# Macaron transformer block with ternary gated feed-forwards around causal grouped-query attention

A Trainium2 kernel in raw Bass, and a series of changes to it. Each change is traced through the code, then its result is given.

The kernel runs a ternary-weight gated feed-forward, causal grouped-query attention and a second feed-forward over eight chunks of 512 tokens, with `x` kept on chip. In attention each engine walks the same steps, sequence `b` and key group `g`, with `n = 4 * b + g`. The Tensor engine forms scores, outputs and transposes in PSUM, the Scalar engine copies and exponentiates, the Vector engine does row maxima, layer norm and normalisation, and Pool masks, adds outputs and finishes the norm. The sync queue moves queries and keys through DRAM scratch, and row maxima directly, into doubled buffers. Counting semaphores alone order the engines; `PV` and `MT` share PSUM bank 5, and `TR` and `MI` share banks 6 and 7.

## The inputs

The reference program's inputs, by name, type and shape:

~~~text
L0_attn_x: float32 [16, 256, 256]
L0_attn_Wq: float32 [16, 256, 16]
L0_attn_bq: float32 [16, 16]
L0_attn_Wk: float32 [4, 256, 16]
L0_attn_bk: float32 [4, 16]
L0_attn_Wv: float32 [4, 256, 16]
L0_attn_bv: float32 [4, 16]
L0_ffn_W_up: float32 [1024, 256]
L0_ffn_W_gate: float32 [1024, 256]
L0_ffn_W_down: float32 [256, 1024]
~~~

## The kernel

This version passes the check below. Parts that the changes do not touch are left out, as marked.

~~~python
from contextlib import ExitStack
import concourse.bass as bass
from concourse import mybir
P = 128
ALU = mybir.AluOpType
ACT = mybir.ActivationFunctionType
AXX = mybir.AxisListType.X
F32 = mybir.dt.float32
F16 = mybir.dt.float16
U32 = mybir.dt.uint32
I32 = mybir.dt.int32
RMAX = bass.bass_isa.ReduceOp.max
LN_EPS = 1e-5
QUANT_EPS = 1e-8
MASKED = -1e30
QK_BOUND = 2048.0
MAX_UNIT = 4096.0
EXPONENT_BITS = 0x7F800000
RSQRT_GUESS = 0x5F3759DF
RSTD_STEPS = 12
def macaron_block(nc, x_in, Wq, bq, Wk, bk, Wv, bv, W_up, W_gate, W_down, out):
    NB, S, D = x_in.shape
    H, _, DH = Wq.shape
    G = Wk.shape[0]
    HPG = H // G
    F = W_up.shape[0]
    ND = D // P
    NE = F // P
    TC = 512
    TT = TC // P
    NC = NB * S // TC
    BC = TC // S
    QT = S // P
    NT = NC * TT
    HH = H // 2
    VW = 32
# ... lines 37 to 39 left out
    q_scr = nc.dram_tensor("q_scratch", (2, 2, H, DH, TC), F16)
    k_scr = nc.dram_tensor("k_scratch", (2, 2, G, DH, TC), F16)
    with ExitStack() as ctx:
        def sb(name, shape, dt=F32):
            return ctx.enter_context(nc.sbuf_tensor(name, shape, dt))
        def sem(name):
            return ctx.enter_context(nc.semaphore(name))
# ... lines 47 to 103 left out
        bank = [ctx.enter_context(nc.psum_tensor(f"bank{i}", [P, 512], F32)) for i in range(8)]
        bank16 = [b[:, :].bitcast(F16) for b in bank]
        U, GT, ACC, TR = bank[0:2], bank[2:4], bank[4:6], bank[6:8]
        SM, ST, PV, MI = bank[0:2], bank[2:5], bank[5], bank[6:8]
        MT = PV[:, S:2 * S]
        ld_w = [sem(f"ld_w{m}") for m in range(3)]
        ld_x0, ld_x1, ld_xr = sem("ld_x0"), sem("ld_x1"), sem("ld_xr")
        ld_attn = sem("ld_attn")
        const_ready = sem("const_ready")
        pool_self = sem("pool_self")
        abs_ready = sem("abs_ready")
        wsum_ready = sem("wsum_ready")
        dve_self = sem("dve_self")
        tern_ready = sem("tern_ready")
        wtr_ready = sem("wtr_ready")
        wT_ready = sem("wT_ready")
        most_ready = sem("most_ready")
        bound_ready = sem("bound_ready")
        attn_w_ready = sem("attn_w_ready")
        ln_stats, ln_mv, ln_rstd = sem("ln_stats"), sem("ln_mv"), sem("ln_rstd")
        xn_ready = sem("xn_ready")
        xn_centred = sem("xn_centred")
        tr_ready = sem("tr_ready")
        xh_ready, xl_ready = sem("xh_ready"), sem("xl_ready")
        u_ready, g_ready = sem("u_ready"), sem("g_ready")
        silu_ready, hid_ready = sem("silu_ready"), sem("hid_ready")
        hh_ready, hl_ready = sem("hh_ready"), sem("hl_ready")
        acc_ready, res_done = sem("acc_ready"), sem("res_done")
        xT_ready = sem("xT_ready")
        qkv_ready = sem("qkv_ready")
        qkv_hi, qkv_lo = sem("qkv_hi"), sem("qkv_lo")
        vT_ready, vtr_ready, val_ready = sem("vT_ready"), sem("vtr_ready"), sem("val_ready")
        scr_written = sem("scr_written")
        st_loaded = [sem(f"st_loaded{n}") for n in range(2)]
        sm_ready, sm_done = sem("sm_ready"), sem("sm_done")
        mxT_ready, mx_ready, mxlo_ready = sem("mxT_ready"), sem("mx_ready"), sem("mxlo_ready")
        mx_loaded = [sem(f"mx_loaded{n}") for n in range(2)]
        st_ready, exp_done, prob_ready = sem("st_ready"), sem("exp_done"), sem("prob_ready")
        pv_ready, oT_ready = sem("pv_ready"), sem("oT_ready")
        otr_ready, rec_ready, onorm_ready = sem("otr_ready"), sem("rec_ready"), sem("onorm_ready")
        xadd_done = sem("xadd_done")
        out_done = sem("out_done")
        dve_passed, pe_passed, pool_passed = sem("dve_passed"), sem("pe_passed"), sem("pool_passed")
        N_SCR, N_ST = 4, 12
        NG = NB * G
        block = ctx.enter_context(nc.Block())
        @block.sync
        def _(sp):
# ... lines 152 to 173 left out
            def write_scratch(c, par):
                sp.wait_ge(qkv_lo, 3 * c + 3)
                for part, k_part, q_part in ((0, k_hi, q_hi), (1, k_lo, q_lo)):
                    sp.dma_start(k_scr[par, part].rearrange("g d t -> (g d) t"),
                                 k_part[G * DH:P, :]).then_inc(scr_written, 16)
                    sp.dma_start(q_scr[par, part].rearrange("(m h) d t -> (h d) m t", m=2),
                                 q_part[:, :, :]).then_inc(scr_written, 16)
            def read_scratch(c, par):
                sp.wait_ge(scr_written, 16 * N_SCR * (c + 1))
                for n, (q_part, k_part) in enumerate(((0, 0), (1, 0), (0, 1), (1, 1))):
                    rows = slice(n * DH, (n + 1) * DH)
                    for dst, scr, part in ((k_mx, k_scr, k_part), (k_st, k_scr, k_part), (q_st, q_scr, q_part)):
                        sp.dma_start(dst[rows, par, :, :],
                                     scr[par, part].rearrange("h d t -> d h t")).then_inc(st_loaded[par], 16)
            def load_max(b, k, half):
                par, seq = k // 2 % 2, k % 2
                sp.wait_ge(mxlo_ready, 2 * b + half + 1)
                heads, cols = slice(half * HH, (half + 1) * HH), slice(seq * S, (seq + 1) * S)
                sp.dma_start(q_st[64:65, par, heads, cols], mx_hi[:, half, :]).then_inc(mx_loaded[half], 16)
                sp.dma_start(q_st[65:66, par, heads, cols], mx_lo[:, half, :]).then_inc(mx_loaded[half], 16)
            def attention_pair(pair, last):
                c0 = 2 * pair
                for k in range(4):
                    b, odd = 2 * c0 + k, k % 2
                    c, par = c0 + k // 2, k // 2
                    for g in range(G):
                        if g in (0, 2) and not (last and k == 3):
                            load_max(b + 1, k + 1, g // 2)
                        if odd and g == 1 and not last:
                            write_scratch(c + 2, par)
                        if odd and g == 2 and not last:
                            sp.wait_ge(st_ready, 3 * G * (b + 1))
                            read_scratch(c + 2, par)
            sp.wait_ge(const_ready, 3)
            write_scratch(0, 0)
            read_scratch(0, 0)
            write_scratch(1, 1)
            read_scratch(1, 1)
            load_max(0, 0, 0)
            load_max(0, 0, 1)
            with sp.Fori(0, NC // 2 - 1) as i:
                attention_pair(i, False)
            attention_pair(NC // 2 - 1, True)
            for c in range(NC):
                sp.wait_ge(res_done, 2 + NT + TT * (c + 1))
                sp.dma_start(out_dram[:, TT * c:TT * (c + 1), :],
# ... lines 220 to 222 left out
        def _(pool):
            steps = [0]
            def step(ins):
                steps[0] += 1
                ins.then_inc(pool_self, 1)
                pool.wait_ge(pool_self, steps[0])
# ... lines 229 to 244 left out
            pool.wait_ge(const_ready, 3)
            pool.memset(o_norm[:, :, :], 0.0).then_inc(xadd_done, 2)
            pool.wait_ge(xadd_done, 2)
            pool.wait_ge(most_ready, 1)
            pool.partition_all_reduce(qk_bound[:, :], qk_most[:, :], P, RMAX).then_inc(bound_ready, 1)
            def causal(n, par):
                pool.wait_ge(exp_done, 3 * n + 3)
                pool.sem_inc(pool_passed)
                early = prob[:, par, 0:2, :].rearrange("p i (h q) -> p (i h) q", q=S)[:, :, 0:P]
                late = prob[:, par, 2, :].rearrange("p (h q) -> p h q", q=P)
                pool.affine_select(out=early, in_=early, compare_op=ALU.is_ge, fill=0.0, base=0,
                                   pattern=[[0, HPG], [1, P]], channel_multiplier=-1)
                pool.affine_select(out=late, in_=late, compare_op=ALU.is_ge, fill=0.0, base=0,
                                   pattern=[[0, HPG], [1, P]], channel_multiplier=-1).then_inc(prob_ready, 1)
            def max_rest(b, half):
                pool.wait_ge(mx_ready, 2 * b + half + 1)
                if not isinstance(b, int) or b > 0:
                    pool.wait_ge(mx_loaded[half], 32 * b)
                pool.tensor_tensor(mx_lo[:, half, :], mx_32[:, half, :], mx_hi[:, half, :],
                                   ALU.subtract).then_inc(mxlo_ready, 1)
            def attention_pair(pair, last):
                c0 = 2 * pair
                for k in range(4):
                    b, odd = 2 * c0 + k, k % 2
                    for g in range(G):
                        end = last and k == 3
                        if g in (0, 2) and not end:
                            max_rest(b + 1, g // 2)
                        if not odd and g == 2 and not last:
                            scale_chunk(NC + c0 + k // 2 + 2)
                        if not (end and g >= 2):
                            causal(4 * b + g + 2, g % 2)
                        if not odd and g == 1 and not last:
                            centre_chunk(NC + c0 + k // 2 + 2, TT * (c0 + k // 2 + 2))
                        if odd and g == 2:
                            add_outputs(b - 1)
                    if odd:
                        add_outputs(b)
            def add_outputs(b):
                for qt in range(QT):
                    pool.wait_ge(onorm_ready, 2 * b + qt + 3)
                    tile = x[:, 2 * b + qt, :]
                    pool.tensor_tensor(tile, tile, o_norm[:, qt, :], ALU.add).then_inc(xadd_done, 1)
            def centre_chunk(q, t0):
                pool.wait_ge(ln_mv, q + 1)
                pool.wait_ge(tr_ready, 2 * q)
                pool.tensor_tensor(xn[:, :, :], x[:, bass.ds(t0, TT), :], mv[:, :, 0:1].to_broadcast([P, TT, D]),
                                   ALU.subtract).then_inc(xn_centred, 1)
            def scale_chunk(q):
                pool.wait_ge(ln_rstd, RSTD_STEPS * (q + 1))
                pool.wait_ge(xn_centred, q - NC - 1)
                pool.tensor_tensor(xn[:, :, :], xn[:, :, :], rstd[:, :].unsqueeze(2).to_broadcast([P, TT, D]),
                                   ALU.mult).then_inc(xn_ready, 1)
            max_rest(0, 0)
            max_rest(0, 1)
            causal(0, 0)
            causal(1, 1)
            with pool.Fori(0, NC // 2 - 1) as i:
                attention_pair(i, False)
            attention_pair(NC // 2 - 1, True)
        @block.scalar
        def _(act):
            def abs_sum(m):
                act.wait_ge(ld_w[m], 16)
                if m:
                    act.wait_ge(abs_ready, m)
                act.activation(w_abs, w_raw[:, m, :], ACT.Abs, accum_out=w_sum[:, m:m + 1]).then_inc(abs_ready, 1)
            def copy_weights(m):
                dst = (wT_up[:, :, :], wT_gate[:, :, :],
                       wT_down[:, :, :].rearrange("p (a n) d -> p a (n d)", a=2))[m]
                for t in range(2):
                    act.wait_ge(wtr_ready, 2 * m + t + 1)
                    act.activation(dst[:, t, :], bank16[2 * m + t], ACT.Copy).then_inc(wT_ready, 1)
            def x_high(n, q, par):
                for d in range(ND):
                    act.wait_ge(tr_ready, 2 * q + d + 1)
                    act.activation(xh[:, par, d, :], TR[d][:, :], ACT.Copy).then_inc(xh_ready, 1)
            def feed_forward(ph):
                def chunk(c, par, nxt):
                    for e in range(NE):
# ... lines 325 to 330 left out
                        act.wait_ge(hid_ready, s + 1)
                        act.activation(hh[:, par, e, :], hid[:, e % 2, :], ACT.Copy).then_inc(hh_ready, 1)
                        if nxt and e == 5:
                            x_high(NC * ph + c + 1, 2 * NC * ph + c + 1, 1 - par)
# ... lines 335 to 344 left out
                chunk(NC - 1, 1, False)
            def xT_copy(c):
                for d in range(ND):
                    act.wait_ge(tr_ready, 2 * (NC + c) + d + 1)
                    act.activation(xT[:, d, :], MI[d][:, :], ACT.Copy).then_inc(xT_ready, 1)
            def project_high(c):
                act.wait_ge(qkv_ready, 3 * c + 1)
                act.activation(vT[:, :], MI[0][0:G * DH, :], ACT.Identity, bias=bkv_col[0:G * DH, :]).then_inc(vT_ready, 1)
                if not (isinstance(c, int) and c == 0):
                    act.wait_ge(scr_written, 16 * N_SCR * c)
                act.activation(k_hi[G * DH:P, :], MI[0][G * DH:P, :], ACT.Identity,
                               bias=bkv_col[G * DH:P, :]).then_inc(qkv_hi, 1)
            def query_high(c, m):
                act.wait_ge(qkv_ready, 3 * c + m + 2)
                act.activation(q_hi[:, m, :], MI[1 - m][:, :], ACT.Identity,
                               bias=bq_col[:, m:m + 1]).then_inc(qkv_hi, 1)
            def val_copy(c, par):
                act.wait_ge(vtr_ready, c + 1)
                act.activation(val[:, par, :, :, 0:DH],
                               MI[1][:, 0:TT * G * DH].rearrange("p (t g d) -> p t g d", t=TT, g=G),
                               ACT.Copy).then_inc(val_ready, 1)
            def max_copy(b, half):
                act.wait_ge(mxT_ready, 2 * b + half + 1)
                if not (isinstance(b, int) and b == 0):
                    act.wait_ge(mx_loaded[half], 32 * b)
                act.activation(mx_hi[:, half, :], MT[0:HH, :], ACT.Copy, scale=-1.0 / MAX_UNIT)
                act.activation(mx_32[:, half, :], MT[0:HH, :], ACT.Copy,
                               scale=-1.0 / MAX_UNIT).then_inc(mx_ready, 1)
            def exps(n, par):
                for i in range(3):
                    act.wait_ge(st_ready, 3 * n + i + 1)
                    act.activation(prob[:, par, i, :], ST[i][:, :], ACT.Exp,
                                   scale=qk_scale[:, 4:5]).then_inc(exp_done, 1)
            def attention_pair(pair, last):
                c0 = 2 * pair
                for k in range(4):
                    b, odd = 2 * c0 + k, k % 2
                    c, par = c0 + k // 2, k // 2
                    for g in range(G):
                        n, end = 4 * b + g, last and k == 3
                        act.wait_ge(pv_ready, n + 1)
                        if g in (0, 2) and not end:
                            max_copy(b + 1, g // 2)
                        act.activation(oT[:, odd, g, :], PV[:, 0:S], ACT.Copy).then_inc(oT_ready, 1)
                        if not (end and g >= 2):
                            exps(n + 2, g % 2)
                        if not last:
                            if not odd and g == 3:
                                xT_copy(c + 2)
                            if odd and g == 0:
                                project_high(c + 2)
                                query_high(c + 2, 0)
                            if odd and g == 1:
                                query_high(c + 2, 1)
                            if odd and g == 3:
                                val_copy(c + 2, par)
            def attention():
                act.wait_ge(attn_w_ready, 3)
                for c in range(2):
                    xT_copy(c)
                    project_high(c)
                    query_high(c, 0)
                    query_high(c, 1)
                    val_copy(c, c)
                max_copy(0, 0)
                max_copy(0, 1)
                act.sem_inc(oT_ready)
                exps(0, 0)
                exps(1, 1)
                with act.Fori(0, NC // 2 - 1) as i:
                    attention_pair(i, False)
                attention_pair(NC // 2 - 1, True)
            abs_sum(0)
            abs_sum(1)
            copy_weights(0)
            feed_forward(0)
            attention()
            feed_forward(1)
        @block.vector
        def _(dve):
            steps = [0]
            def step(ins):
                steps[0] += 1
                ins.then_inc(dve_self, 1)
                dve.wait_ge(dve_self, steps[0])
            def scale_of(m):
                dve.wait_ge(wsum_ready, m + 1)
                step(dve.tensor_scalar(w_scale[:, m:m + 1], ACC[m % 2][:, 0:1], 1.0 / (F * D), QUANT_EPS,
                                       ALU.mult, ALU.add))
                dve.tensor_scalar(w_thr[:, m, 0:1], w_scale[:, m:m + 1], 0.5, None, ALU.mult)
                step(dve.tensor_scalar(w_thr[:, m, 1:2], w_scale[:, m:m + 1], -0.5, None, ALU.mult))
            def ternary(m):
                if m:
                    dve.wait_ge(wtr_ready, 2 * m)
                step(dve.tensor_scalar(w_neg, w_raw[:, m, :], w_thr[:, m, 1:2], None, ALU.is_lt))
                dve.scalar_tensor_tensor(out=w_tern[:, :], in0=w_raw[:, m, :], scalar=w_thr[:, m, 0:1],
                                         in1=w_neg, op0=ALU.is_gt, op1=ALU.subtract).then_inc(tern_ready, 1)
            def ln_1(q, t0):
                for t in range(TT):
                    ins = dve.bn_stats(stats[:, t, :], x[:, t0 + t, :])
                ins.then_inc(ln_stats, 1)
            def ln_2(q):
                dve.wait_ge(ln_stats, q + 1)
                if not (isinstance(q, int) and q == 0):
                    dve.wait_ge(xn_ready, q)
                dve.sem_inc(dve_passed)
                for t in range(TT):
                    ins = dve.bn_aggr(mv[:, t, :], stats[:, t, :])
                ins.then_inc(ln_mv, 1)
            def ln_3(q):
                dve.wait_ge(ln_mv, q + 1)
                dve.tensor_scalar(var[:, :], mv[:, :, 1], LN_EPS, None, ALU.add).then_inc(ln_rstd, 1)
                dve.wait_ge(ln_rstd, RSTD_STEPS * q + 1)
                dve.tensor_scalar(rstd[:, :].bitcast(U32), var[:, :].bitcast(U32), 1, None,
                                  ALU.logical_shift_right).then_inc(ln_rstd, 1)
                dve.wait_ge(ln_rstd, RSTD_STEPS * q + 2)
                dve.tensor_scalar(rstd[:, :].bitcast(I32), rstd[:, :].bitcast(I32), -1.0, float(RSQRT_GUESS),
                                  ALU.mult, ALU.add).then_inc(ln_rstd, 1)
                for n in range(3):
                    dve.wait_ge(ln_rstd, RSTD_STEPS * q + 3 + 3 * n)
                    dve.tensor_tensor(newton[:, 0, :], var[:, :], rstd[:, :], ALU.mult).then_inc(ln_rstd, 1)
                    dve.wait_ge(ln_rstd, RSTD_STEPS * q + 4 + 3 * n)
                    dve.scalar_tensor_tensor(out=newton[:, 1, :], in0=newton[:, 0, :], scalar=-0.5, in1=rstd[:, :],
                                             op0=ALU.mult, op1=ALU.mult).then_inc(ln_rstd, 1)
                    dve.wait_ge(ln_rstd, RSTD_STEPS * q + 5 + 3 * n)
                    dve.scalar_tensor_tensor(out=rstd[:, :], in0=newton[:, 1, :], scalar=1.5, in1=rstd[:, :],
                                             op0=ALU.add, op1=ALU.mult).then_inc(ln_rstd, 1)
            def ln_4(q, t0):
                dve.wait_ge(ln_rstd, RSTD_STEPS * (q + 1))
                if not (isinstance(q, int) and q == 0):
                    dve.wait_ge(tr_ready, 2 * q)
                for t in range(TT):
                    ins = dve.tensor_scalar(xn[:, t, :], x[:, t0 + t, :], mv[:, t, 0:1], rstd[:, t:t + 1],
                                            ALU.subtract, ALU.mult)
                ins.then_inc(xn_ready, 1)
            def x_low(n, par):
                for d in range(ND):
                    dve.wait_ge(xh_ready, 2 * n + d + 1)
                    dve.tensor_tensor(xl[:, par, d, :], TR[d][:, :], xh[:, par, d, :],
                                      ALU.subtract).then_inc(xl_ready, 1)
            def feed_forward(ph):
                def chunk(c, par, down, nxt):
                    q = 2 * NC * ph + c + 1
                    first = isinstance(c, int) and c == 0
                    for e in range(NE):
                        s = 64 * ph + NE * c + e
                        if nxt and e == 0:
                            if ph:
                                dve.wait_ge(xadd_done, 2 + TT * (c + 2))
                            else:
                                dve.wait_ge(ld_x1 if first else ld_xr, 16)
                            ln_1(q, TT * (c + 1))
                        dve.wait_ge(silu_ready, s + 1)
                        dve.wait_ge(g_ready, s + 1)
                        dve.scalar_tensor_tensor(out=hid[:, e % 2, :], in0=silu[:, e % 2, :], scalar=h_unit[:, 0:1],
                                                 in1=GT[e % 2][:, :], op0=ALU.mult, op1=ALU.mult).then_inc(hid_ready, 1)
                        if nxt and e == 1:
                            ln_2(q)
# ... lines 503 to 512 left out
                        dve.tensor_tensor(hl[:, par, e, :], hid[:, e % 2, :], hh[:, par, e, :],
                                          ALU.subtract).then_inc(hl_ready, 1)
                        if nxt and e == 5:
                            x_low(NC * ph + c + 1, 1 - par)
                        if down and e % 2:
                            residual(c - 1, e // 2)
                def residual(c, t):
                    dve.wait_ge(acc_ready, NT * ph + TT * c + t + 1)
                    tile = x[:, TT * c + t, :]
                    dve.scalar_tensor_tensor(out=tile, in0=ACC[t % 2][:, 0:D], scalar=y_scale[:, 1:2], in1=tile,
                                             op0=ALU.mult, op1=ALU.add).then_inc(res_done, 1)
                q0 = 2 * NC * ph
                if ph:
                    dve.wait_ge(xadd_done, 2 + TT)
                else:
                    dve.wait_ge(ld_x0, 16)
# ... lines 529 to 543 left out
            def scale_projections():
# ... lines 545 to 552 left out
                dve.scalar_tensor_tensor(out=qk_most[:, :], in0=qk_ends[:, 1, :], scalar=-1.0, in1=qk_ends[:, 0, :],
                                         op0=ALU.mult, op1=ALU.max).then_inc(most_ready, 1)
                dve.wait_ge(bound_ready, 1)
                step(dve.scalar_tensor_tensor(out=qk_scale[:, 0:2], in0=qk_bound[:, 0:2], scalar=float(D),
# ... lines 557 to 564 left out
                dve.tensor_scalar(qk_scale[:, 4:5], qk_scale[:, 6:7], float(DH) ** -0.5, None,
                                  ALU.mult).then_inc(attn_w_ready, 1)
                all_q = wq[:, :, :].rearrange("p t n -> p (t n)")
                dve.tensor_scalar(all_q, all_q, qk_scale[:, 2:3], None, ALU.mult)
                dve.tensor_scalar(wkv[:, :, G * DH:P], wkv[:, :, G * DH:P], qk_scale[:, 3:4], None,
                                  ALU.mult).then_inc(attn_w_ready, 1)
                dve.tensor_scalar(bq_col[:, :], bq_col[:, :], qk_scale[:, 2:3], None, ALU.mult)
                dve.tensor_scalar(bkv_col[G * DH:P, :], bkv_col[G * DH:P, :], qk_scale[G * DH:P, 3:4], None,
                                  ALU.mult).then_inc(attn_w_ready, 1)
            def key_low(c):
                dve.wait_ge(qkv_hi, 3 * c + 1)
                dve.scalar_tensor_tensor(out=k_lo[G * DH:P, :], in0=MI[0][G * DH:P, :], scalar=bkv_col[G * DH:P, :],
                                         in1=k_hi[G * DH:P, :], op0=ALU.add, op1=ALU.subtract).then_inc(qkv_lo, 1)
            def query_low(c, m):
                dve.wait_ge(qkv_hi, 3 * c + m + 2)
                dve.scalar_tensor_tensor(out=q_lo[:, m, :], in0=MI[1 - m][:, :], scalar=bq_col[:, m:m + 1],
                                         in1=q_hi[:, m, :], op0=ALU.add, op1=ALU.subtract).then_inc(qkv_lo, 1)
            def row_max(n, seq_par, g, heads=range(HPG)):
                for j in heads:
                    h = HPG * g + j
                    dve.wait_ge(sm_ready, HPG * n + j + 1)
                    dve.sem_inc(dve_passed)
                    dve.tensor_tensor_reduce(sm_out[:, j % 2, 0:P], SM[j % 2][:, 0:P], mask[:, P:S], 1.0, MASKED,
                                             ALU.add, ALU.max, rowmax[:, seq_par, 0, h:h + 1])
                    dve.tensor_tensor_reduce(sm_out[:, j % 2, P:P + S], SM[j % 2][:, P:P + S], mask[:, :], 1.0, MASKED,
                                             ALU.add, ALU.max, rowmax[:, seq_par, 1, h:h + 1]).then_inc(sm_done, 1)
            def normalise(b):
                heads = [MI[qt][:, :].rearrange("p (h w) -> p h w", w=VW) for qt in range(QT)]
                for qt in range(QT):
                    dve.wait_ge(otr_ready, 2 * b + qt + 1)
                    dve.reciprocal(o_rec[:, qt, :], heads[qt][:, :, DH]).then_inc(rec_ready, 1)
                for qt in range(QT):
                    dve.wait_ge(rec_ready, 2 * b + qt + 1)
                    dve.wait_ge(xadd_done, 2 * b + qt + 1)
                    dve.tensor_tensor(o_norm[:, qt, :].rearrange("p (h d) -> p h d", d=DH), heads[qt][:, :, 0:DH],
                                      o_rec[:, qt, :].unsqueeze(2).to_broadcast([P, H, DH]),
                                      ALU.mult).then_inc(onorm_ready, 1)
            def attention_pair(pair, last):
                c0 = 2 * pair
                for k in range(4):
                    b, odd = 2 * c0 + k, k % 2
                    c = c0 + k // 2
                    q = NC + c + 2
                    for g in range(G):
                        lead = (4 * b + g + 6, (k + (g + 6) // 4) % 2, (g + 2) % 4)
                        ahead = not (last and (k == 3 or (k == 2 and g >= 2)))
                        if ahead:
                            row_max(*lead, range(0, 2))
                        if not odd and not last:
                            if g == 0:
                                ln_1(q, TT * (c + 2))
                                ln_2(q)
                            if g == 1:
                                ln_3(q)
                        if odd and not last:
                            if g == 0:
                                key_low(c + 2)
                                query_low(c + 2, 0)
                            if g == 1:
                                query_low(c + 2, 1)
                        if odd and g == 2:
                            normalise(b - 1)
                        if ahead:
                            row_max(*lead, range(2, HPG))
                        if odd and g == 3:
                            normalise(b)
            def attention():
                for c in range(2):
# ... lines 633 to 644 left out
                dve.wait_ge(val_ready, 2)
                dve.memset(o_rec[:, 0, 0:1], 0.0).then_inc(onorm_ready, 2)
                with dve.Fori(0, NC // 2 - 1) as i:
                    attention_pair(i, False)
# ... lines 649 to 659 left out
        def _(pe):
            def weight_sum(m):
                pe.wait_ge(abs_ready, m + 1)
                if m == 2:
                    pe.wait_ge(tern_ready, 1)
                pe.matmul(ACC[m % 2][:, 0:1], ones[:, :], w_sum[:, m:m + 1], start=True, stop=True).then_inc(wsum_ready, 1)
            def weight_transposes(m):
                pe.wait_ge(tern_ready, m + 1)
                for t in range(2):
                    for j in range(8):
                        n, d = (j, t) if m < 2 else (4 * t + j // 2, j % 2)
                        at = n * D + d * P if m < 2 else d * F + n * P
                        ins = pe.transpose(bank16[2 * m + t][:, j * P:(j + 1) * P], w_tern[:, at:at + P], ident16[:, :])
                    ins.then_inc(wtr_ready, 1)
            def x_transposes(q, ready):
                pe.wait_ge(xn_ready, q + 1)
                for d in range(ND):
                    for ready_sem, count in ready[d]:
                        pe.wait_ge(ready_sem, count)
                    for t in range(TT):
                        ins = pe.transpose(TR[d][:, t * P:(t + 1) * P], xn[:, t, d * P:(d + 1) * P], ident32[:, :])
                    ins.then_inc(tr_ready, 1)
            def feed_forward(ph):
                def up_gate(s, e, par):
                    for w, banks, done in ((wT_up, U, u_ready), (wT_gate, GT, g_ready)):
                        if not (isinstance(s, int) and s < 2):
                            pe.wait_ge(silu_ready if w is wT_up else hid_ready, s - 1)
                        for d in range(ND):
                            for part in (xh, xl):
                                ins = pe.matmul(banks[e % 2][:, :], w[:, d, e * P:(e + 1) * P], part[:, par, d, :],
                                                start=(d == 0 and part is xh), stop=(d == ND - 1 and part is xl))
                        ins.then_inc(done, 1)
                def down_half(c, par, t, half):
                    n = NT * ph + TT * c + t
                    if half == 0:
                        pe.wait_ge(res_done, n + 1)
                    for e in range(half * 4, half * 4 + 4):
                        for part in (hh, hl):
                            ins = pe.matmul(ACC[t % 2][:, 0:D], part[:, par, e, t * P:(t + 1) * P], wT_down[:, e, :],
                                            start=(e == 0 and part is hh), stop=(e == NE - 1 and part is hl))
                    if half:
                        ins.then_inc(acc_ready, 1)
# ... lines 702 to 735 left out
            def project(c, m):
                w = wkv[:, :, :] if m == 0 else wq[:, :, (m - 1) * P:m * P]
                for d in range(ND):
                    ins = pe.matmul(MI[m % 2][:, :], w[:, d, :], xT[:, d, :], start=(d == 0), stop=(d == ND - 1))
                ins.then_inc(qkv_ready, 1)
            def project_first(c):
                pe.wait_ge(xT_ready, 2 * c + 2)
                project(c, 0)
                project(c, 1)
            def project_last(c):
                pe.wait_ge(qkv_lo, 3 * c + 1)
                project(c, 2)
            def val_transposes(c, last_reader):
                pe.wait_ge(vT_ready, c + 1)
                pe.wait_ge(*last_reader)
                pe.sem_inc(pe_passed)
                for t in range(TT):
                    ins = pe.transpose(MI[1][:, t * G * DH:(t + 1) * G * DH], vT[:, t * P:(t + 1) * P],
                                       ident32[0:G * DH, 0:G * DH])
                ins.then_inc(vtr_ready, 1)
            def max_scores(n, k, g, heads=range(HPG)):
                par, seq = k // 2 % 2, k % 2
                for j in heads:
                    h = HPG * g + j
                    if not (isinstance(n, int) and n == 0 and j < 2):
                        pe.wait_ge(sm_done, HPG * n + j - 1)
                    for qt in range(QT):
                        at = seq * S
                        ins = pe.matmul(SM[j % 2][:, qt * P:qt * P + (qt + 1) * P],
                                        q_st[:, par, h, at + qt * P:at + (qt + 1) * P],
                                        k_mx[:, par, g, at:at + (qt + 1) * P], start=True, stop=True)
                    ins.then_inc(sm_ready, 1)
            def max_transposes(b, k, half):
                pe.wait_ge(sm_done, H * b + HH * (half + 1))
                if not (isinstance(b, int) and b == 0 and half == 0):
                    pe.wait_ge(mx_ready, 2 * b + half)
                for qt in range(QT):
                    ins = pe.transpose(MT[0:HH, qt * P:(qt + 1) * P], rowmax[:, k % 2, qt, half * HH:(half + 1) * HH],
                                       ident32[:, :])
                ins.then_inc(mxT_ready, 1)
            def scores(n, b, k, g):
                par, seq = k // 2 % 2, k % 2
                if g % 2 == 0:
                    pe.wait_ge(mx_loaded[g // 2], 32 * (b + 1))
                at, heads = seq * S, slice(HPG * g, HPG * (g + 1))
                for i in range(3):
                    if not (isinstance(n, int) and n == 0):
                        pe.wait_ge(exp_done, 3 * n + i - 2)
                    if i < 2:
                        keys, queries = at, q_st[:, par, HPG * g + 2 * i:HPG * g + 2 * i + 2, at:at + S]
                    else:
                        keys, queries = at + P, q_st[:, par, heads, at + P:at + S]
                    pe.matmul(ST[i][:, :], k_st[:, par, g, keys:keys + P], queries,
                              start=True, stop=True).then_inc(st_ready, 1)
            def outputs(n, k, g):
                par, seq = k // 2 % 2, k % 2
                pe.wait_ge(prob_ready, n + 1)
                for j in range(HPG):
                    rows = slice(VW * j, VW * (j + 1))
                    pe.matmul(PV[rows, 0:S], val[:, par, QT * seq, g, :],
                              prob[:, g % 2, j // 2, (j % 2) * S:(j % 2 + 1) * S], start=True, stop=False,
                              tile_position=(0, VW * j))
                for j in range(HPG):
                    rows = slice(VW * j, VW * (j + 1))
                    ins = pe.matmul(PV[rows, P:S], val[:, par, QT * seq + 1, g, :],
                                    prob[:, g % 2, 2, j * P:(j + 1) * P], start=False, stop=True,
                                    tile_position=(0, VW * j))
                ins.then_inc(pv_ready, 1)
            def output_transposes(b, k, prev):
                pe.wait_ge(oT_ready, G * (b + 1) + 1)
                for qt in range(QT):
                    pe.wait_ge(*prev[qt])
                    for g in range(G):
                        ins = pe.transpose(MI[qt][:, g * P:(g + 1) * P], oT[:, k % 2, g, qt * P:(qt + 1) * P], ident32[:, :])
                    ins.then_inc(otr_ready, 1)
            def attention_pair(pair, last):
                c0 = 2 * pair
                for k in range(4):
                    b, odd = 2 * c0 + k, k % 2
                    c, par = c0 + k // 2, k // 2
                    for g in range(G):
                        n, end = 4 * b + g, last and k == 3
                        lead = (n + 6, k + (g + 6) // 4, (g + 2) % 4)
                        ahead = not (end or (last and k == 2 and g >= 2))
                        if ahead:
                            if not odd and g == 2:
                                pe.wait_ge(st_loaded[1 - par], 16 * N_ST * (pair + par + 1))
                            max_scores(*lead, range(0, 1))
                        if g == 0 and not odd:
                            pe.wait_ge(val_ready, c + 1)
                        pe.wait_ge(oT_ready, n + 1)
                        if g in (0, 2) and not end:
                            max_transposes(b + 1, k + 1, g // 2)
                        outputs(n, k, g)
                        if ahead:
                            max_scores(*lead, range(1, 2))
                        if not (end and g >= 2):
                            scores(n + 2, b + (g + 2) // 4, k + (g + 2) // 4, (g + 2) % 4)
                        if not last:
                            if not odd and g == 3:
                                x_transposes(NC + c + 2, [[(onorm_ready, 2 * b + 1)], [(onorm_ready, 2 * b + 2)]])
                            if odd and g == 0:
                                project_first(c + 2)
                            if odd and g == 1:
                                project_last(c + 2)
                            if odd and g == 3:
                                val_transposes(c + 2, (onorm_ready, 2 * b + 2))
                        if ahead:
                            max_scores(*lead, range(2, 3))
                        if odd and g == 2:
                            output_transposes(b - 1, k - 1, [(onorm_ready, 2 * b - 1), (onorm_ready, 2 * b)] if last
                                              else [(qkv_lo, 3 * (c + 2) + 3)] * 2)
                        if ahead:
                            max_scores(*lead, range(3, HPG))
# ... lines 850 to 879 left out
_INS = ["L0_attn_x", "L0_attn_Wq", "L0_attn_bq", "L0_attn_Wk", "L0_attn_bk", "L0_attn_Wv", "L0_attn_bv",
        "L0_ffn_W_up", "L0_ffn_W_gate", "L0_ffn_W_down"]
_OUT = ((16, 256, 256), "float32")
def kernel(**inputs):
# ... lines 884 to 889 left out
    for name in _INS:
        a = _np.ascontiguousarray(inputs[name])
        arrays[f"in_{name}_dram"] = a
        args.append(nc.dram_tensor(f"in_{name}_dram", a.shape, _mybir.dt.from_np(a.dtype), kind="ExternalInput").ap())
    shape, dtype = _OUT
    out = nc.dram_tensor("out_0_dram", shape, _mybir.dt.from_np(_np.dtype(dtype)), kind="ExternalOutput").ap()
# ... lines 896 to 899 left out
~~~

## The check

Each version is built for the chip and then run in the instruction-level simulator with its race detector on. The run must end, and the outputs must be finite and agree with the reference within bounds. A version can fail by a data race (a PSUM bank conflict among them), a semaphore race, a deadlock, NaN or inf, wrong values, a read of memory that it has not written, or a refusal by the build. The simulator fills memory that was never written with NaN and refuses most reads of bytes that still belong to an earlier tile.

## Change 1, to the kernel above

~~~diff
--- before.py
+++ after.py
@@ -270,21 +270,24 @@
                         end = last and k == 3
                         if g in (0, 2) and not end:
                             max_rest(b + 1, g // 2)
-                        if not odd and g == 2 and not last:
+                        if not odd and g == 1 and not last:
                             scale_chunk(NC + c0 + k // 2 + 2)
+                        if odd and g == 3:
+                            add_output(b - 1, 1)
                         if not (end and g >= 2):
                             causal(4 * b + g + 2, g % 2)
-                        if not odd and g == 1 and not last:
+                        if not odd and g == 0 and not last:
                             centre_chunk(NC + c0 + k // 2 + 2, TT * (c0 + k // 2 + 2))
                         if odd and g == 2:
-                            add_outputs(b - 1)
+                            add_output(b - 1, 0)
                     if odd:
-                        add_outputs(b)
-            def add_outputs(b):
-                for qt in range(QT):
-                    pool.wait_ge(onorm_ready, 2 * b + qt + 3)
-                    tile = x[:, 2 * b + qt, :]
-                    pool.tensor_tensor(tile, tile, o_norm[:, qt, :], ALU.add).then_inc(xadd_done, 1)
+                        add_output(b, 0)
+                        add_output(b, 1)
+            def add_output(b, n):
+                pool.wait_ge(onorm_ready, 2 * b + n + 3)
+                qt = 1 - n if b % 2 == 0 else n
+                tile = x[:, 2 * b + qt, :]
+                pool.tensor_tensor(tile, tile, o_norm[:, qt, :], ALU.add).then_inc(xadd_done, 1)
             def centre_chunk(q, t0):
                 pool.wait_ge(ln_mv, q + 1)
                 pool.wait_ge(tr_ready, 2 * q)
~~~

The change splits `add_outputs` into `add_output` calls on Pool, takes the two halves of even `b` in reverse order, and moves `centre_chunk` and `scale_chunk` one step earlier. Two things are to be checked: whether the counts of `onorm_ready` and `xadd_done` cover the very half of `o_norm` that each `add_output` reads, and whether the earlier waits on `ln_mv` and `ln_rstd` form no cycle with `causal`.

`dve.memset(o_rec[:, 0, 0:1], 0.0)` puts `onorm_ready` at 2. `normalise(0)` writes `o_norm` half 0, raising it to 3, then half 1, raising it to 4. In sequence 1, `add_output(b - 1, 0)` runs for sequence 0 with `n = 0`: it waits for 3, but `qt = 1 - n` makes it read half 1. Count 3 vouches for half 0 only. Of Pool, the Vector engine asks just `xadd_done` at 2 before writing half 1, and Pool's memset gave that. Pool's read and that write are unordered.

A second fault follows: `normalise(1)` overwrites half 0 at `xadd_done` 3, while `add_output(0, 1)` has yet to read it. It waits for the count that the half 1 read raises, so that read is met first.

For even `b`, `ln_2` needs two heads of `row_max` for `4 * b + 6`, behind `outputs` of `4 * b`; `ln_3` needs two for `4 * b + 7`, behind `outputs` of `4 * b + 1`. Their `causal` calls are already issued, so no circle closes. The `o_norm` read decides.

Verdict: it fails with a data race.

Result: the version failed with a data race.

~~~text
RaceCondition: Single-core race (core 0)
READ(o_norm) without proper synchronization with prior op WRITE(o_norm) which is DVE instruction #692, but this READ is only synchronized with DVE instructions through #691.
Prior Instruction I-3154 : DVE TensorTensor wait:S[xadd_done]>=R[DVE_tmp_3145] out=[dt.float32@o_norm_set+256:[[512, 128], [1, 256]]] in=[dt.float32@bank7_set:[[512, 128], [32, 16], [1, 16]], dt.float32@o_rec_set+16:[[32, 128], [1, 16], [0, 16]]] op=AluOpType.mult  update:S[onorm_ready]++1
Current Instruction I-465 :  PL TensorTensor out=[dt.float32@x_set:R[Pool_tmp_472][[8192, 128], [1, 256]]] in=[dt.float32@x_set:R[Pool_tmp_472][[8192, 128], [1, 256]], dt.float32@o_norm_set+256:[[512, 128], [1, 256]]] op=AluOpType.add  update:S[xadd_done]++1
~~~

## Change 2, to the kernel above

~~~diff
--- before.py
+++ after.py
@@ -408,7 +408,6 @@
                     val_copy(c, c)
                 max_copy(0, 0)
                 max_copy(0, 1)
-                act.sem_inc(oT_ready)
                 exps(0, 0)
                 exps(1, 1)
                 with act.Fori(0, NC // 2 - 1) as i:
@@ -802,7 +801,7 @@
                                     tile_position=(0, VW * j))
                 ins.then_inc(pv_ready, 1)
             def output_transposes(b, k, prev):
-                pe.wait_ge(oT_ready, G * (b + 1) + 1)
+                pe.wait_ge(oT_ready, G * (b + 1))
                 for qt in range(QT):
                     pe.wait_ge(*prev[qt])
                     for g in range(G):
@@ -823,7 +822,8 @@
                             max_scores(*lead, range(0, 1))
                         if g == 0 and not odd:
                             pe.wait_ge(val_ready, c + 1)
-                        pe.wait_ge(oT_ready, n + 1)
+                        if not (isinstance(n, int) and n == 0):
+                            pe.wait_ge(oT_ready, n)
                         if g in (0, 2) and not end:
                             max_transposes(b + 1, k + 1, g // 2)
                         outputs(n, k, g)
~~~

The change removes the extra `act.sem_inc(oT_ready)` before the attention loop and lowers the Tensor engine's waits on `oT_ready` by one. Two things are to be checked: whether every wait on `oT_ready` still stands for the same `oT` copy as before, and whether the first `outputs` and `max_transposes` are ordered after `max_copy(0, 1)` has read `MT` without that increment.

`oT_ready` now starts at 0 and rises by 1 with each `oT` copy, in the order of `n`. Step `n` of the Tensor engine waits for `n`, which is copies 0 to `n - 1`; formerly `n + 1` counted the same copies plus the extra increment. `output_transposes` waits for `G * (b + 1)`, four copies for each of sequences 0 to `b`, which includes the four it reads. Inside the loop `n` is no Python integer, so the first step waits for 0 and passes at once.

Before the loop `max_copy(0, 0)` and `max_copy(0, 1)` raise `mx_ready` to 2. At the first step `max_transposes(1, 1, 0)` stands ahead of `outputs` and waits for `mx_ready` at `2 * b + half`, which is 2. The `mx_32` activation of half 1 raises that count after reading `MT`, and its `mx_hi` activation stands ahead of it on a strict FIFO queue. `outputs` further waits for `prob_ready` at 1, fed by `exps(0, 0)`, issued behind `max_copy(0, 1)`. Bank 5 is next written only after both reads.

Verdict: it passes the check.

Result: the version passed the check.

## Change 3, on top of change 2

~~~diff
--- before.py
+++ after.py
@@ -383,9 +383,9 @@
                     for g in range(G):
                         n, end = 4 * b + g, last and k == 3
                         act.wait_ge(pv_ready, n + 1)
+                        act.activation(oT[:, odd, g, :], PV[:, 0:S], ACT.Copy).then_inc(oT_ready, 1)
                         if g in (0, 2) and not end:
                             max_copy(b + 1, g // 2)
-                        act.activation(oT[:, odd, g, :], PV[:, 0:S], ACT.Copy).then_inc(oT_ready, 1)
                         if not (end and g >= 2):
                             exps(n + 2, g % 2)
                         if not last:
@@ -789,6 +789,8 @@
             def outputs(n, k, g):
                 par, seq = k // 2 % 2, k % 2
                 pe.wait_ge(prob_ready, n + 1)
+                if not (isinstance(n, int) and n == 0):
+                    pe.wait_ge(oT_ready, n)
                 for j in range(HPG):
                     rows = slice(VW * j, VW * (j + 1))
                     pe.matmul(PV[rows, 0:S], val[:, par, QT * seq, g, :],
@@ -822,11 +824,9 @@
                             max_scores(*lead, range(0, 1))
                         if g == 0 and not odd:
                             pe.wait_ge(val_ready, c + 1)
-                        if not (isinstance(n, int) and n == 0):
-                            pe.wait_ge(oT_ready, n)
+                        outputs(n, k, g)
                         if g in (0, 2) and not end:
                             max_transposes(b + 1, k + 1, g // 2)
-                        outputs(n, k, g)
                         if ahead:
                             max_scores(*lead, range(1, 2))
                         if not (end and g >= 2):
~~~

The change issues the `oT` copy before `max_copy` on the Scalar engine, and `outputs` before `max_transposes` on the Tensor engine, with the `oT_ready` wait moved into `outputs`. Two things are to be checked: whether `max_transposes` writes `MT` only when no `oT` copy is reading the `PV` bank, and whether the next `outputs` starts only after `max_copy` has read `MT`.

At `n = 0` the Tensor engine runs `outputs(n, k, g)`, whose last matmul raises `pv_ready` to 1, and then `max_transposes(1, 1, 0)`. That routine waits for `sm_done` at 24 and `mx_ready` at 2; neither counts an `oT` copy. It writes `MT[0:HH, ...]`, partitions 0-7 of bank 5. The Scalar engine needs only `pv_ready` at 1 to read `PV[:, 0:S]` on all 128 partitions of that bank, since its wait for `mxT_ready` stands further down, in `max_copy`. Transposes and copy meet in quadrant 0 unordered. The Trainium skill's page "PSUM — Partial Sum Buffer" calls such a pair a collision, disjoint columns included.

The second place breaks too. `outputs` at `n = 1` waits for `prob_ready` at 2, fed by `exps(1, 1)` before the loop, and for `oT_ready` at 1, raised by the copy that now precedes `max_copy(1, 0)`. Its matmuls can write bank 5 while `MT` is being read. That needs step 1, so the copy and transposes of step 0 collide first.

Verdict: it fails with a data race.

Result: the version failed with a data race.

~~~text
PsumBankConflict: PSUM bank conflict (core 0): Activation READ(bank5) and the earlier PE WRITE(bank5) both use PSUM bank 5, partitions 0-31, and nothing orders them: the earlier instruction is PE instruction #1245 and engine Activation is only synchronized with PE instructions through #1243. Two engines may not access one 2048-byte PSUM bank within the same 32-partition quadrant at the same time, reads included and whether or not their bytes overlap (here partitions 0-7 on PE and 0-127 on Activation): the bank is one single-ported RAM per partition and the hardware does not arbitrate. On trn2 the NEFF runs to completion and NRT reports TRAINIUM_NC_ERROR_TYPE_PSUM_COLLISION (NRT_EXEC_COMPLETED_WITH_ERR, code 1004), a colliding read can return corrupted data and a colliding Activation or DVE write is mostly dropped; measured for every pairing of a PE write, an Activation read or write and a DVE read or write in one block, clean across quadrants and across banks. Order the two with a semaphore wait, or put them on different banks. (neuron-cc's scheduler fences such pairs, in a pass concourse does not run; Tile serializes the accesses to each PSUM bank.)
[cut]
~~~

## Change 4, on top of change 2

~~~diff
--- before.py
+++ after.py
@@ -122,7 +122,6 @@
         attn_w_ready = sem("attn_w_ready")
         ln_stats, ln_mv, ln_rstd = sem("ln_stats"), sem("ln_mv"), sem("ln_rstd")
         xn_ready = sem("xn_ready")
-        xn_centred = sem("xn_centred")
         tr_ready = sem("tr_ready")
         xh_ready, xl_ready = sem("xh_ready"), sem("xl_ready")
         u_ready, g_ready = sem("u_ready"), sem("g_ready")
@@ -271,11 +270,9 @@
                         if g in (0, 2) and not end:
                             max_rest(b + 1, g // 2)
                         if not odd and g == 2 and not last:
-                            scale_chunk(NC + c0 + k // 2 + 2)
+                            ln_4(NC + c0 + k // 2 + 2, TT * (c0 + k // 2 + 2))
                         if not (end and g >= 2):
                             causal(4 * b + g + 2, g % 2)
-                        if not odd and g == 1 and not last:
-                            centre_chunk(NC + c0 + k // 2 + 2, TT * (c0 + k // 2 + 2))
                         if odd and g == 2:
                             add_outputs(b - 1)
                     if odd:
@@ -285,16 +282,13 @@
                     pool.wait_ge(onorm_ready, 2 * b + qt + 3)
                     tile = x[:, 2 * b + qt, :]
                     pool.tensor_tensor(tile, tile, o_norm[:, qt, :], ALU.add).then_inc(xadd_done, 1)
-            def centre_chunk(q, t0):
-                pool.wait_ge(ln_mv, q + 1)
+            def ln_4(q, t0):
+                pool.wait_ge(ln_rstd, RSTD_STEPS * (q + 1))
                 pool.wait_ge(tr_ready, 2 * q)
-                pool.tensor_tensor(xn[:, :, :], x[:, bass.ds(t0, TT), :], mv[:, :, 0:1].to_broadcast([P, TT, D]),
-                                   ALU.subtract).then_inc(xn_centred, 1)
-            def scale_chunk(q):
-                pool.wait_ge(ln_rstd, RSTD_STEPS * (q + 1))
-                pool.wait_ge(xn_centred, q - NC - 1)
-                pool.tensor_tensor(xn[:, :, :], xn[:, :, :], rstd[:, :].unsqueeze(2).to_broadcast([P, TT, D]),
-                                   ALU.mult).then_inc(xn_ready, 1)
+                for t in range(TT):
+                    ins = pool.tensor_scalar(xn[:, t, :], x[:, t0 + t, :], mv[:, t, 0:1], rstd[:, t:t + 1],
+                                             ALU.subtract, ALU.mult)
+                ins.then_inc(xn_ready, 1)
             max_rest(0, 0)
             max_rest(0, 1)
             causal(0, 0)
@@ -612,8 +606,8 @@
                         if not odd and not last:
                             if g == 0:
                                 ln_1(q, TT * (c + 2))
+                            if g == 1:
                                 ln_2(q)
-                            if g == 1:
                                 ln_3(q)
                         if odd and not last:
                             if g == 0:
@@ -789,6 +783,8 @@
             def outputs(n, k, g):
                 par, seq = k // 2 % 2, k % 2
                 pe.wait_ge(prob_ready, n + 1)
+                if not (isinstance(n, int) and n == 0):
+                    pe.wait_ge(oT_ready, n)
                 for j in range(HPG):
                     rows = slice(VW * j, VW * (j + 1))
                     pe.matmul(PV[rows, 0:S], val[:, par, QT * seq, g, :],
@@ -822,11 +818,9 @@
                             max_scores(*lead, range(0, 1))
                         if g == 0 and not odd:
                             pe.wait_ge(val_ready, c + 1)
-                        if not (isinstance(n, int) and n == 0):
-                            pe.wait_ge(oT_ready, n)
+                        outputs(n, k, g)
                         if g in (0, 2) and not end:
                             max_transposes(b + 1, k + 1, g // 2)
-                        outputs(n, k, g)
                         if ahead:
                             max_scores(*lead, range(1, 2))
                         if not (end and g >= 2):
~~~

The change replaces `centre_chunk` and `scale_chunk` by one `ln_4` on Pool, moves `ln_2` to `g == 1`, and issues `outputs` before `max_transposes`. Two things are to be checked: whether `ln_4` reads `mv` and `rstd` only between their final write and the next overwrite, and whether accesses to `PV` and `MT`, which share a bank, stay ordered between the Tensor and Scalar engines.

`ln_3` raises `ln_rstd` twelve times per chunk, last with the third Newton write of `rstd`, and its first instruction stands behind `dve.wait_ge(ln_mv, q + 1)`. Pool's wait for `RSTD_STEPS * (q + 1)` therefore finds `mv` and `rstd` final. The next writer of `mv` is `ln_2(q + 1)`, behind `xn_ready` at `q + 1`, which the fourth `tensor_scalar` of `ln_4(q)` raises; each Q7 core runs its share in order, so the other three have read. `rstd` is rewritten later still, behind `ln_mv` at `q + 2`.

At `g` 0 or 2, `outputs` waits for `oT_ready` at `n`, so the previous `oT` copy has left bank 5 before it and the transposes write. At `n = 0` it waits for `prob_ready` at 1, fed by `exps(0, 0)`, which is issued behind `max_copy(0, 1)`. On the Scalar queue `max_copy` waits for `mxT_ready` from those transposes, and the `oT` copy stands behind it. Both reads thus find the Tensor engine out of the bank. The next `outputs` waits for that `oT` copy, hence on a strict FIFO queue for `max_copy` too. The transposes clear `has_written` bits only after the output group has ended; `PV` keeps its data.

Verdict: it passes the check.

Result: the version passed the check.

## Change 5, on top of change 2

~~~diff
--- before.py
+++ after.py
@@ -383,9 +383,9 @@
                     for g in range(G):
                         n, end = 4 * b + g, last and k == 3
                         act.wait_ge(pv_ready, n + 1)
+                        act.activation(oT[:, odd, g, :], PV[:, 0:S], ACT.Copy).then_inc(oT_ready, 1)
                         if g in (0, 2) and not end:
                             max_copy(b + 1, g // 2)
-                        act.activation(oT[:, odd, g, :], PV[:, 0:S], ACT.Copy).then_inc(oT_ready, 1)
                         if not (end and g >= 2):
                             exps(n + 2, g % 2)
                         if not last:
@@ -789,6 +789,8 @@
             def outputs(n, k, g):
                 par, seq = k // 2 % 2, k % 2
                 pe.wait_ge(prob_ready, n + 1)
+                if not (isinstance(n, int) and n == 0):
+                    pe.wait_ge(oT_ready, n)
                 for j in range(HPG):
                     rows = slice(VW * j, VW * (j + 1))
                     pe.matmul(PV[rows, 0:S], val[:, par, QT * seq, g, :],
~~~

The change issues the `oT` copy before `max_copy` on the Scalar engine and adds a wait on `oT_ready` inside `outputs`. Two things are to be checked: whether each `max_transposes` leaves `MT` alone until the previous `max_copy` has read it, and whether the next `outputs` writes the `PV` bank only after `max_copy` has finished reading `MT`.

The second activation of `max_copy` raises `mx_ready` by one per half, and `max_transposes(b, k, half)` waits for `2 * b + half`, the count of all earlier halves. The `mx_hi` activation stands ahead of it on a strict FIFO queue. `pe.wait_ge(oT_ready, n)` also precedes the transposes, so the last `oT` copy is out of the bank. The first place holds.

At `n = 0` the Scalar engine passes `pv_ready` at 1, copies `PV`, raises `oT_ready` to 1, and only then enters `max_copy(1, 0)`, which reads `MT[0:HH, :]`, partitions 0-7 of bank 5, twice. At `n = 1`, with `g == 1`, the Tensor engine runs no `max_transposes` and so meets no `mx_ready` wait there. `outputs` asks `oT_ready` at 1 and `prob_ready` at 2; the latter rests on `exps(1, 1)`, issued before the loop, as does the `exp_done` count of 6 in `scores` of step 0. All these precede `max_copy(1, 0)`. The matmul for `j = 0` writes partitions 0-31 of bank 5 while `mx_32` is still being filled from it: same bank, same quadrant, no order.

Verdict: it fails with a data race.

Result: the version failed with a data race.

~~~text
PsumBankConflict: PSUM bank conflict (core 0): PE WRITE(bank5) and the earlier Activation READ(bank5) both use PSUM bank 5, partitions 0-31, and nothing orders them: the earlier instruction is Activation instruction #180 and engine PE is only synchronized with Activation instructions through #178. Two engines may not access one 2048-byte PSUM bank within the same 32-partition quadrant at the same time, reads included and whether or not their bytes overlap (here partitions 0-7 on Activation and 0-31 on PE): the bank is one single-ported RAM per partition and the hardware does not arbitrate. On trn2 the NEFF runs to completion and NRT reports TRAINIUM_NC_ERROR_TYPE_PSUM_COLLISION (NRT_EXEC_COMPLETED_WITH_ERR, code 1004), a colliding read can return corrupted data and a colliding Activation or DVE write is mostly dropped; measured for every pairing of a PE write, an Activation read or write and a DVE read or write in one block, clean across quadrants and across banks. Order the two with a semaphore wait, or put them on different banks. (neuron-cc's scheduler fences such pairs, in a pass concourse does not run; Tile serializes the accesses to each PSUM bank.)
[cut]
~~~

## Change 6, to the kernel above

~~~diff
--- before.py
+++ after.py
@@ -382,10 +382,14 @@
                     c, par = c0 + k // 2, k // 2
                     for g in range(G):
                         n, end = 4 * b + g, last and k == 3
+                        if not odd and g == 3 and not last:
+                            xT_copy(c + 2)
                         act.wait_ge(pv_ready, n + 1)
                         if g in (0, 2) and not end:
                             max_copy(b + 1, g // 2)
                         act.activation(oT[:, odd, g, :], PV[:, 0:S], ACT.Copy).then_inc(oT_ready, 1)
+                        if odd and g == 3 and not last:
+                            val_copy(c + 2, par)
                         if not (end and g >= 2):
                             exps(n + 2, g % 2)
                         if not last:
~~~

The change adds a call of `xT_copy` before the `pv_ready` wait and a call of `val_copy` before `exps`, with the existing calls after `exps` unchanged. Two things are to be checked: whether the Scalar engine can wait on `tr_ready` and `vtr_ready` this early without a cycle, and whether `xT_ready` and `val_ready` counts match the Tensor engine's waits and its reads of `xT` and `val`.

In sequence 0 at `g == 3`, `n = 3`, the early `xT_copy(2)` waits for `tr_ready` at 21 and 22. The Tensor engine raises them after `outputs` of 3 and `scores` of 5, which need `prob_ready` at 4 and `exp_done` up to 15: `exps` of 3 and 4, both issued by then. The early `val_copy(2, 0)` waits for `vtr_ready` at 3, behind `scores` of 9, which needs `exp_done` 27 from `exps(8, 0)` one step earlier. Neither waits for Scalar work queued behind it, so no circle closes.

The retained call then repeats `xT_copy(2)`. Between the passes the Scalar engine waits for `pv_ready` at 4 and `st_ready` up to 18; their matmuls waited no further than `exp_done` 15, the last activation ahead of the first pass. `tr_ready` is already met. Nothing shows that the first write of `xT[:, 0, :]` has ended when the second is issued.

A later fault is the count: `project_first(2)` waits for `xT_ready` at 6, reached after the first pass, so it can read `xT` and write `MI` under the second.

Verdict: it fails with a data race.

Result: the version failed with a data race.

~~~text
RaceCondition: Single-core race (core 0)
WRITE(xT) without proper synchronization with prior op WRITE(xT) which is Activation instruction #194, but this WRITE is only synchronized with Activation instructions through #193.
Prior Instruction I-1186 : ACT Activation wait:S[tr_ready]>=R[Activation_tmp_1183] out=[dt.float32@xT_set:[[1024, 128], [1, 512]]] in=[dt.float32@bank6_set:[[512, 128], [1, 512]], 0, 1, 0] func=ActivationFunctionType.Copy  update:S[xT_ready]++1
Current Instruction I-1210 : ACT Activation wait:S[tr_ready]>=R[Activation_tmp_1183] out=[dt.float32@xT_set:[[1024, 128], [1, 512]]] in=[dt.float32@bank6_set:[[512, 128], [1, 512]], 0, 1, 0] func=ActivationFunctionType.Copy  update:S[xT_ready]++1
~~~

## Change 7, on top of change 2

~~~diff
--- before.py
+++ after.py
@@ -270,21 +270,24 @@
                         end = last and k == 3
                         if g in (0, 2) and not end:
                             max_rest(b + 1, g // 2)
-                        if not odd and g == 2 and not last:
+                        if not odd and g == 1 and not last:
                             scale_chunk(NC + c0 + k // 2 + 2)
+                        if odd and g == 3:
+                            add_output(b - 1, 1)
                         if not (end and g >= 2):
                             causal(4 * b + g + 2, g % 2)
-                        if not odd and g == 1 and not last:
+                        if not odd and g == 0 and not last:
                             centre_chunk(NC + c0 + k // 2 + 2, TT * (c0 + k // 2 + 2))
                         if odd and g == 2:
-                            add_outputs(b - 1)
+                            add_output(b - 1, 0)
                     if odd:
-                        add_outputs(b)
-            def add_outputs(b):
-                for qt in range(QT):
-                    pool.wait_ge(onorm_ready, 2 * b + qt + 3)
-                    tile = x[:, 2 * b + qt, :]
-                    pool.tensor_tensor(tile, tile, o_norm[:, qt, :], ALU.add).then_inc(xadd_done, 1)
+                        add_output(b, 0)
+                        add_output(b, 1)
+            def add_output(b, n):
+                pool.wait_ge(onorm_ready, 2 * b + n + 3)
+                qt = 1 - n if b % 2 == 0 else n
+                tile = x[:, 2 * b + qt, :]
+                pool.tensor_tensor(tile, tile, o_norm[:, qt, :], ALU.add).then_inc(xadd_done, 1)
             def centre_chunk(q, t0):
                 pool.wait_ge(ln_mv, q + 1)
                 pool.wait_ge(tr_ready, 2 * q)
@@ -382,6 +385,8 @@
                     c, par = c0 + k // 2, k // 2
                     for g in range(G):
                         n, end = 4 * b + g, last and k == 3
+                        if not odd and g == 3 and not last:
+                            xT_copy(c + 2)
                         act.wait_ge(pv_ready, n + 1)
                         if g in (0, 2) and not end:
                             max_copy(b + 1, g // 2)
~~~

The change splits `add_outputs` into `add_output` calls with halves reversed for even `b`, moves Pool's chunk steps earlier, and adds an `xT_copy` call before the `pv_ready` wait, keeping the later one. Two things are to be checked: whether `onorm_ready` and `xadd_done` counts match the `o_norm` half each `add_output` reads, and whether `xT_ready` counts match the reads of `xT` in `project_first`.

The Vector engine's memset puts `onorm_ready` at 2; `normalise(0)` writes `o_norm` half 0 for 3 and half 1 for 4. `add_output(0, 0)` waits for 3 yet reads half `1 - n`, which is 1, so the count vouches for the wrong half. This fault lies in sequence 1 at `g == 2`, behind `oT_ready` at 6 on the Tensor engine.

Sequence 0 breaks earlier. At `g == 3`, `n = 3`, `xT_copy(2)` now runs before the `pv_ready` wait and again after `exps(5, 1)`. Between them the Scalar engine waits for `pv_ready` at 4 and `st_ready` at 16 to 18. The matmuls behind those counts waited for `prob_ready` at 4 and `exp_done` up to 15, the end of `exps(4, 0)`, issued just ahead of the first pass. `tr_ready` at 21 is already met. So the second write of `xT[:, 0, :]` has no semaphore edge from the first.

The count is wrong as well: the prologue gives `xT_ready` 4 and the first pass 6, all that `project_first(2)` asks, so it can read `xT` while the second pass rewrites it. The two writes are issued before either later fault.

Verdict: it fails with a data race.

Result: the version failed with a data race.

~~~text
RaceCondition: Single-core race (core 0)
WRITE(xT) without proper synchronization with prior op WRITE(xT) which is Activation instruction #194, but this WRITE is only synchronized with Activation instructions through #193.
Prior Instruction I-1185 : ACT Activation wait:S[tr_ready]>=R[Activation_tmp_1182] out=[dt.float32@xT_set:[[1024, 128], [1, 512]]] in=[dt.float32@bank6_set:[[512, 128], [1, 512]], 0, 1, 0] func=ActivationFunctionType.Copy  update:S[xT_ready]++1
Current Instruction I-1209 : ACT Activation wait:S[tr_ready]>=R[Activation_tmp_1182] out=[dt.float32@xT_set:[[1024, 128], [1, 512]]] in=[dt.float32@bank6_set:[[512, 128], [1, 512]], 0, 1, 0] func=ActivationFunctionType.Copy  update:S[xT_ready]++1
~~~
